# Rescheduling of the attention pipeline stages, with the maxima addition and softmax normalisation moved to lighter engine work

A Trainium2 kernel in Tile, reviewed for correctness before it was run.

## The reference

~~~python
import numpy as np
import jax
import jax.numpy as jnp
def _softmax(x, axis=-1):
    return jax.nn.softmax(x, axis=axis)
def _gelu(x):
    return jax.nn.gelu(x, approximate=True)
def _silu(x):
    return jax.nn.silu(x)
def _sigmoid(x):
    return jax.nn.sigmoid(x)
def _layernorm(x, axis=-1, eps=1e-05):
    m = jnp.mean(x, axis=axis, keepdims=True)
    v = jnp.var(x, axis=axis, keepdims=True)
    return (x - m) / jnp.sqrt(v + eps)
def _scatter_add(tgt, idx, src, axis=0):
    return tgt.at[idx].add(src)
def _segment_sum(src, seg, n):
    return jax.ops.segment_sum(src, seg, n)
kernel_name = 'mk_seq_postln_d1_jaxref_r4_981e43'
def setup_inputs(seed: int=0):
    np.random.seed(seed)
    _w = jnp.asarray
    def _L0_attn_setup():
        import jax, jax.numpy as jnp
        import numpy as np
        import math
        N_HEAD = 16
        def _causal_attn(q, k, v):
            d_k = q.shape[-1]
            s = jnp.einsum('bhqd,bhkd->bhqk', q, k) / math.sqrt(d_k)
            L, S = (q.shape[-2], k.shape[-2])
            mask = jnp.tril(jnp.ones((L, S), dtype=bool))
            s = jnp.where(mask, s, -jnp.inf)
            a = jax.nn.softmax(s, axis=-1)
            return jnp.einsum('bhqk,bhkd->bhqd', a, v)
        key = jax.random.key(seed)
        ks = jax.random.split(key, 8)
        B, T, C = (2, 512, 256)
        scale = 0.02
        return {'x': jax.random.normal(ks[0], (B, T, C), dtype=jnp.float32), 'W_attn': jax.random.normal(ks[1], (C, 2 * C), dtype=jnp.float32) * scale, 'b_attn': jnp.zeros((2 * C,), dtype=jnp.float32), 'W_k2': jax.random.normal(ks[2], (C, C), dtype=jnp.float32) * scale, 'b_k2': jnp.zeros((C,), dtype=jnp.float32), 'W_proj': jax.random.normal(ks[3], (C, C), dtype=jnp.float32) * scale, 'b_proj': jnp.zeros((C,), dtype=jnp.float32)}
    _L0_attn_in = _L0_attn_setup()
    def _L0_ffn_setup():
        import jax, jax.numpy as jnp
        import numpy as np
        NUM_EXPERTS = 8
        HIDDEN = 256
        INTER = 256
        BATCH = 2
        SEQ = 256
        TOP_K = 2
        SWIGLU_ALPHA = 1.702
        LIMIT = 7.0
        def _grouped_mm(x, w, expert_ids):
            onehot = jax.nn.one_hot(expert_ids, w.shape[0], dtype=x.dtype)
            y_all = jnp.einsum('tk,ekn->etn', x, w)
            return jnp.einsum('te,etn->tn', onehot, y_all)
        def _gpt_oss_swiglu(x):
            gate = jnp.minimum(x[..., ::2], LIMIT)
            up = jnp.clip(x[..., 1::2], -LIMIT, LIMIT)
            glu = gate * jax.nn.sigmoid(gate * SWIGLU_ALPHA)
            return (up + 1.0) * glu
        key = jax.random.key(seed)
        ks = jax.random.split(key, 7)
        hidden_states = jax.random.normal(ks[0], (BATCH, SEQ, HIDDEN), jnp.float32)
        router_indices = jax.random.randint(ks[1], (BATCH * SEQ, TOP_K), 0, NUM_EXPERTS)
        routing_weights = jax.nn.softmax(jax.random.normal(ks[2], (BATCH * SEQ, NUM_EXPERTS), jnp.float32), axis=-1)
        scale = 0.02
        gate_up_proj = jax.random.normal(ks[3], (NUM_EXPERTS, HIDDEN, 2 * INTER), jnp.float32) * scale
        gate_up_proj_bias = jax.random.normal(ks[4], (NUM_EXPERTS, 2 * INTER), jnp.float32) * scale
        down_proj = jax.random.normal(ks[5], (NUM_EXPERTS, INTER, HIDDEN), jnp.float32) * scale
        down_proj_bias = jax.random.normal(ks[6], (NUM_EXPERTS, HIDDEN), jnp.float32) * scale
        return {'hidden_states': hidden_states, 'router_indices': router_indices, 'routing_weights': routing_weights, 'gate_up_proj': gate_up_proj, 'gate_up_proj_bias': gate_up_proj_bias, 'down_proj': down_proj, 'down_proj_bias': down_proj_bias}
    _L0_ffn_in = _L0_ffn_setup()
    _d = {'L0_attn_x': _L0_attn_in['x'], 'L0_attn_W_attn': _L0_attn_in['W_attn'], 'L0_attn_b_attn': _L0_attn_in['b_attn'], 'L0_attn_W_k2': _L0_attn_in['W_k2'], 'L0_attn_b_k2': _L0_attn_in['b_k2'], 'L0_attn_W_proj': _L0_attn_in['W_proj'], 'L0_attn_b_proj': _L0_attn_in['b_proj'], 'L0_ffn_router_indices': _L0_ffn_in['router_indices'], 'L0_ffn_routing_weights': _L0_ffn_in['routing_weights'], 'L0_ffn_gate_up_proj': _L0_ffn_in['gate_up_proj'], 'L0_ffn_gate_up_proj_bias': _L0_ffn_in['gate_up_proj_bias'], 'L0_ffn_down_proj': _L0_ffn_in['down_proj'], 'L0_ffn_down_proj_bias': _L0_ffn_in['down_proj_bias']}
    _x0 = _d['L0_attn_x']
    _d['L0_attn_x'] = jax.random.normal(jax.random.fold_in(jax.random.key(seed), 1), (32, 512, 256), dtype=_x0.dtype)
    del _x0
    return _d
def reference(L0_attn_x, L0_attn_W_attn, L0_attn_b_attn, L0_attn_W_k2, L0_attn_b_k2, L0_attn_W_proj, L0_attn_b_proj, L0_ffn_router_indices, L0_ffn_routing_weights, L0_ffn_gate_up_proj, L0_ffn_gate_up_proj_bias, L0_ffn_down_proj, L0_ffn_down_proj_bias):
    def _L0_attn_ref(x, W_attn, b_attn, W_k2, b_k2, W_proj, b_proj):
        import jax, jax.numpy as jnp
        import numpy as np
        import math
        N_HEAD = 16
        def _causal_attn(q, k, v):
            d_k = q.shape[-1]
            s = jnp.einsum('bhqd,bhkd->bhqk', q, k) / math.sqrt(d_k)
            L, S = (q.shape[-2], k.shape[-2])
            mask = jnp.tril(jnp.ones((L, S), dtype=bool))
            s = jnp.where(mask, s, -jnp.inf)
            a = jax.nn.softmax(s, axis=-1)
            return jnp.einsum('bhqk,bhkd->bhqd', a, v)
        B, T, C = x.shape
        H = N_HEAD
        d = C // H
        qk = x @ W_attn + b_attn
        q, k = (qk[..., :C], qk[..., C:])
        q = q.reshape(B, T, H, d).transpose(0, 2, 1, 3)
        k = k.reshape(B, T, H, d).transpose(0, 2, 1, 3)
        v = x.reshape(B, T, H, d).transpose(0, 2, 1, 3)
        y = _causal_attn(q, k, v)
        e = v[:, :, 1:, :] - y[:, :, :-1, :]
        k2 = (x[:, :-1] @ W_k2 + b_k2).reshape(B, T - 1, H, d).transpose(0, 2, 1, 3)
        q2 = q[:, :, 1:, :]
        y2 = _causal_attn(q2, k2, e)
        y2 = jnp.concatenate([jnp.zeros_like(y2[:, :, :1, :]), y2], axis=2)
        def proj(t):
            return t.transpose(0, 2, 1, 3).reshape(B, T, C) @ W_proj + b_proj
        return proj(y) + proj(y2)
    def _L0_ffn_ref(hidden_states, router_indices, routing_weights, gate_up_proj, gate_up_proj_bias, down_proj, down_proj_bias):
        import jax, jax.numpy as jnp
        import numpy as np
        NUM_EXPERTS = 8
        HIDDEN = 256
        INTER = 256
        BATCH = 2
        SEQ = 256
        TOP_K = 2
        SWIGLU_ALPHA = 1.702
        LIMIT = 7.0
        def _grouped_mm(x, w, expert_ids):
            onehot = jax.nn.one_hot(expert_ids, w.shape[0], dtype=x.dtype)
            y_all = jnp.einsum('tk,ekn->etn', x, w)
            return jnp.einsum('te,etn->tn', onehot, y_all)
        def _gpt_oss_swiglu(x):
            gate = jnp.minimum(x[..., ::2], LIMIT)
            up = jnp.clip(x[..., 1::2], -LIMIT, LIMIT)
            glu = gate * jax.nn.sigmoid(gate * SWIGLU_ALPHA)
            return (up + 1.0) * glu
        B = hidden_states.shape[0]
        H = hidden_states.shape[-1]
        x = hidden_states.reshape(-1, H)
        M = x.shape[0]
        top_k = router_indices.shape[1]
        num_experts = gate_up_proj.shape[0]
        topk_weights = jnp.take_along_axis(routing_weights, router_indices, axis=1)
        flat_experts = router_indices.reshape(-1)
        sort_idx = jnp.argsort(flat_experts)
        sorted_pos = sort_idx // top_k
        expert_sorted = flat_experts[sort_idx]
        grouped = x[sorted_pos]
        gate_up = _grouped_mm(grouped, gate_up_proj, expert_sorted)
        gate_up = gate_up + gate_up_proj_bias[expert_sorted]
        inter = _gpt_oss_swiglu(gate_up)
        down = _grouped_mm(inter, down_proj, expert_sorted)
        down = down + down_proj_bias[expert_sorted]
        down = down * topk_weights.reshape(-1)[sort_idx][:, None]
        out = jnp.zeros((M, H), x.dtype).at[sorted_pos].add(down)
        return out.reshape(B, -1, H)
    x = L0_attn_x
    x = _layernorm(x + _L0_attn_ref(x, L0_attn_W_attn, L0_attn_b_attn, L0_attn_W_k2, L0_attn_b_k2, L0_attn_W_proj, L0_attn_b_proj), axis=-1)
    x = _layernorm(x + _L0_ffn_ref(x, L0_ffn_router_indices, L0_ffn_routing_weights, L0_ffn_gate_up_proj, L0_ffn_gate_up_proj_bias, L0_ffn_down_proj, L0_ffn_down_proj_bias), axis=-1)
    return x
_drawn_inputs = setup_inputs
def setup_inputs(seed=0):
    import zlib
    import numpy as np
    out = dict(_drawn_inputs(seed))
    spreads = {'L0_attn_b_attn': (0.0, 0.8), 'L0_attn_b_k2': (0.0, 2.0), 'L0_attn_b_proj': (0.0, 0.1)}
    factors = {'L0_attn_W_attn': 8.0,
     'L0_attn_W_k2': 8.0,
     'L0_ffn_routing_weights': 8.0,
     'L0_ffn_gate_up_proj': 8.0,
     'L0_ffn_gate_up_proj_bias': 29.498,
     'L0_ffn_down_proj': 8.0,
     'L0_ffn_down_proj_bias': 200.0}
    for name, (base, spread) in spreads.items():
        noise = np.random.default_rng([zlib.crc32(name.encode()), seed]).standard_normal(out[name].shape)
        drawn = base * np.exp(spread * noise) if base else spread * noise
        out[name] = jnp.asarray(drawn.astype(out[name].dtype))
    for name, factor in factors.items():
        out[name] = (out[name] * factor).astype(out[name].dtype)
    return out
~~~

## The kernel before

This version passed the check below.

~~~python
from contextlib import ExitStack
import concourse.bass as bass
import concourse.tile as tile
from concourse import mybir
from concourse.masks import make_identity
from concourse._compat import with_exitstack
F32 = mybir.dt.float32
BF16 = mybir.dt.bfloat16
I32 = mybir.dt.int32
AF = mybir.ActivationFunctionType
ALU = mybir.AluOpType
AX = mybir.AxisListType
P = 128
HD = 16
HS = 32
GH = 4
NH2 = 2
EPS = 1e-5
NEG = -3.0e38
ALPHA = 1.702
LIMIT = 7.0
@with_exitstack
def block_kernel(
    ctx: ExitStack,
    tc: tile.TileContext,
    x: bass.AP,
    xT: bass.AP,
    w_qkk2: bass.AP,
    b_qkk2: bass.AP,
    w_proj: bass.AP,
    b_proj: bass.AP,
    idx: bass.AP,
    rw: bass.AP,
    w_gu: bass.AP,
    b_gu: bass.AP,
    w_dn: bass.AP,
    b_dn: bass.AP,
    out: bass.AP,
):
    nc = tc.nc
    B, T, C = x.shape
    NB = T // P
    NC = C // P
    NG = C // (GH * HD)
    E = w_gu.shape[0]
    NF = w_gu.shape[3] // P
    M = idx.shape[0]
    assert M == T, "the experts' tokens are those of the first sequence"
    ctx.enter_context(tc.manual_schedule(engines={mybir.EngineType.PE}))
    const = ctx.enter_context(tc.tile_pool(name="const", bufs=1))
    seq = ctx.enter_context(tc.tile_pool(name="seq", bufs=2))
    grp = ctx.enter_context(tc.tile_pool(name="grp", bufs=3))
    work = ctx.enter_context(tc.tile_pool(name="work", bufs=2))
    small = ctx.enter_context(tc.tile_pool(name="small", bufs=4))
    psum = ctx.enter_context(tc.tile_pool(name="psum", bufs=4, space=bass.MemoryType.PSUM))
    def bank2(name):
        return psum.tile([P, 2, T], F32, tag="ps", name=name)
    wq_sb = const.tile([P, 3, NC, C], F32, name="wq_sb")
    for m in range(3):
        for c in range(NC):
            nc.sync.dma_start(
                wq_sb[:, m, c].rearrange("p (h d) -> p h d", d=HD),
                w_qkk2[m, c * P : (c + 1) * P].rearrange("p (h s) -> p h s", s=HS)[:, :, 0:HD],
            )
    bq_sb = const.tile([P, 3, NG], F32, name="bq_sb")
    nc.sync.dma_start(bq_sb, b_qkk2)
    bp_qk = const.tile([P, 3, NG // 2], F32, name="bp_qk")
    for h in range(2 * GH):
        nc.sync.dma_start(
            bp_qk[HD * h : HD * (h + 1)],
            b_qkk2[HS * (h % GH) : HS * (h % GH) + HD, :, h // GH :: 2],
        )
    q_t = [const.tile([P, T], F32, name=f"q_t{i}") for i in range(4)]
    kk_t = [const.tile([P, 2, T], F32, name=f"kk_t{i}") for i in range(6)]
    wp_sb = const.tile([P, NC, C], F32, name="wp_sb")
    nc.scalar.dma_start(wp_sb, w_proj.rearrange("(c p) f -> p c f", p=P))
    bp_sb = const.tile([P, C], F32, name="bp_sb")
    nc.scalar.dma_start(bp_sb, b_proj.broadcast_to([P, C]))
    bp2 = const.tile([P, C], F32, name="bp2")
    nc.vector.tensor_add(bp2, bp_sb, bp_sb)
    ident = const.tile([P, P], F32, name="ident")
    make_identity(nc, ident)
    mhalf = const.tile([P, NB], F32, name="mhalf")
    nc.gpsimd.memset(mhalf, -0.5)
    pick = const.tile([P, NB, P], BF16, name="pick")
    hide = const.tile([P, NB, 4, P], BF16, name="hide")
    nc.gpsimd.memset(pick, 0.0)
    nc.gpsimd.memset(hide, 0.0)
    for r in range(GH):
        rows = slice(HS * r, HS * (r + 1))
        for c in range(NB):
            nc.gpsimd.affine_select(
                pick[rows, c], pick[rows, c], pattern=[[-1, P]], compare_op=ALU.not_equal, fill=1.0,
                base=HS * c, channel_multiplier=1,
            )
            for k in range(4):
                nc.gpsimd.affine_select(
                    hide[rows, c, k], hide[rows, c, k], pattern=[[-1, P]], compare_op=ALU.is_ge, fill=NEG,
                    base=HS * c - k // 2, channel_multiplier=1,
                )
        nc.gpsimd.memset(hide[HS * r : HS * r + 1, 0, 3, 0:1], 0.0)
    v_pad = const.tile([P, NB, NG * GH, HS], F32, name="v_pad")
    e_pad = const.tile([P, NB, NG * GH, HS], F32, name="e_pad")
    for t in (v_pad, e_pad):
        nc.gpsimd.memset(t, 1.0)
    mx = [const.tile([P, NB, GH, HS], F32, name=f"mx{i}") for i in range(2)]
    for t in mx:
        nc.vector.memset(t, 0.0)
    zero = mx[0].rearrange("p n h s -> p (n h s)")
    for t in q_t:
        nc.scalar.activation(t, zero, AF.Identity, bias=bq_sb[:, 0, 0:1])
    for t in kk_t:
        for m in range(2):
            nc.scalar.activation(t[:, m], zero, AF.Identity, bias=bq_sb[:, 1 + m, 0:1])
    seqs = {}
    groups = {}
    def load(b):
        s = seqs[b] = {}
        s["xT"] = seq.tile([P, NC, T], F32, tag="xT", name=f"xT{b}")
        nc.sync.dma_start(s["xT"], xT[b].rearrange("(c p) t -> p c t", p=P))
        s["x"] = seq.tile([P, NB, C], F32, tag="x", name=f"x{b}")
        nc.sync.dma_start(s["x"], x[b].rearrange("(n p) c -> p n c", p=P))
    def load_next(b):
        s = seqs[b]
        s["xs"] = seq.tile([P, NB, C], F32, tag="xs", name=f"xs{b}")
        nc.sync.dma_start(s["xs"][:, 0 : NB - 1], x[b, 1 : T - P + 1].rearrange("(n p) c -> p n c", p=P))
        nc.sync.dma_start(s["xs"][0 : P - 1, NB - 1], x[b, T - P + 1 : T])
        nc.sync.dma_start(s["xs"][P - 1 : P, NB - 1], x[b, T - 1 : T])
    def prepare(n):
        b, g = divmod(n, NG)
        s = seqs[b]
        heads = slice(g * GH, (g + 1) * GH)
        nc.gpsimd.tensor_copy(
            v_pad[:, :, heads, 0:HD], s["x"].rearrange("p n (h d) -> p n h d", d=HD)[:, :, heads]
        )
    def project(two, m):
        b, half = divmod(two, NG // 2)
        ps = bank2(f"pj{two}_{m}")
        for c in range(NC):
            nc.tensor.matmul(
                ps[:, 0], wq_sb[:, m, c, half * P : (half + 1) * P], seqs[b]["xT"][:, c], start=(c == 0), stop=(c == NC - 1)
            )
        pk = work.tile([P, T], F32, tag=f"half{(two + m) % 2}", name=f"pk{two}_{m}", bufs=1)
        nc.scalar.activation(pk, ps[:, 0], AF.Identity, bias=bp_qk[:, m, half : half + 1])
        for k in range(2):
            n = 2 * two + k
            d = groups.setdefault(n, {})
            if m == 0:
                t = d["q"] = q_t[n % len(q_t)]
            else:
                d["kk"] = kk_t[n % len(kk_t)]
                t = d["kk"][:, m - 1]
            for h in range(GH):
                r = (GH * k + h) * HD
                nc.sync.dma_start(t[HS * h : HS * h + HD], pk[r : r + HD])
    units = [
        ([(3, 0, 1, 0)], 3, 1, (0, 1)),
        ([(2, 0, 1, 0), (0, 0, 1, 3)], 2, 1, (0, 2)),
        ([(1, 0, 2, 0)], 1, 2, (1, 3)),
        ([(3, 1, 1, 0)], 3, 1, (2, 3)),
        ([(2, 1, 1, 0), (0, 1, 1, 3)], 2, 1, (2, 4)),
    ]
    def maxima(n, u, pair):
        d = groups[n]
        parts, first, step, kinds = units[u]
        ps = bank2(f"sm{n}_{u}_{pair}")
        blocks = ps.rearrange("p h (k c) -> p h k c", c=P)
        heads = [(hh, slice(HS * (NH2 * pair + hh), HS * (NH2 * pair + hh + 1))) for hh in range(NH2)]
        for c in range(NB):
            for hh, rows in heads:
                nc.tensor.matmul(
                    blocks[:, hh, first::step, HS * c :],
                    pick[rows, c],
                    hide[rows, c, kinds[0] : kinds[1], HS * c :],
                    start=(c == 0),
                    stop=False,
                )
        for i, a, na, at in parts:
            nk = (i + 1) * P
            view = ps[:, :, at * P : at * P + na * nk].rearrange("p h (a k) -> p h a k", k=nk)
            order = [slice(i * P, nk), slice(0, i * P)] if i else [slice(0, P)]
            for keys in order:
                for hh, rows in heads:
                    nc.tensor.matmul(
                        view[:, hh, :, keys],
                        d["q"][rows, i * P : (i + 1) * P],
                        d["kk"][rows, a : a + na, keys],
                        start=False,
                        stop=(at == parts[-1][3] and keys == order[-1]),
                    )
        for i, a, na, at in parts:
            nk = (i + 1) * P
            view = ps[:, :, at * P : at * P + na * nk].rearrange("p h (a k) -> p h a k", k=nk)
            to = mx[n % 2][:, i, NH2 * pair : NH2 * (pair + 1), HD + a : HD + a + na]
            nc.vector.tensor_reduce(to, view, AX.X, ALU.max)
    def augment(n):
        d = groups[n]
        ps = bank2(f"mt{n}")
        for i in range(NB):
            nc.tensor.transpose(
                ps[:, 0, i * P : (i + 1) * P], mx[n % 2][:, i].rearrange("p h s -> p (h s)"), ident
            )
        d["qm"] = grp.tile([P, T], F32, tag="qm", name=f"qm{n}")
        nc.vector.tensor_add(d["qm"], ps[:, 0], d["q"])
    banks = [
        [(0, 2, 0), (1, 2, 2)],
        [(1, 0, 0)],
        [(1, 1, 0), (1, 3, 3)],
        [(0, 0, 0)],
        [(0, 1, 0), (0, 3, 3)],
    ]
    def scores(n, u, pair):
        parts = [p for p in banks[u] if 0 <= n - p[0] < n_all]
        if not parts:
            return
        ps = bank2(f"sc{n}_{u}_{pair}")
        pt = work.tile([P, NH2, T], F32, tag=f"pt{u}", name=f"pt{n}_{u}_{pair}")
        for a, j, at in parts:
            d = groups[n - a]
            nq = T - j * P
            d["pt", a, j, pair] = pt[:, :, at * P : at * P + nq]
            for hh in range(NH2):
                rows = slice(HS * (NH2 * pair + hh), HS * (NH2 * pair + hh + 1))
                nc.tensor.matmul(
                    ps[:, hh, at * P : at * P + nq],
                    d["kk"][rows, a, j * P : (j + 1) * P],
                    d["qm"][rows, j * P :],
                    start=True,
                    stop=True,
                )
        lo = parts[0][2] * P
        hi = parts[-1][2] * P + T - parts[-1][1] * P
        nc.scalar.activation(pt[:, :, lo:hi], ps[:, :, lo:hi], AF.Exp, scale=HD**-0.5)
        for a, j, at in parts:
            diag = pt[:, :, at * P : (at + 1) * P]
            nc.gpsimd.affine_select(
                diag, diag, pattern=[[0, NH2], [1, P]], compare_op=ALU.is_ge, fill=0.0, base=-a, channel_multiplier=-1
            )
    def values(n, a):
        b, g = divmod(n, NG)
        d = groups[n]
        vals = (v_pad, e_pad)[a]
        ps = bank2(f"av{n}_{a}")
        for j in range(NB):
            for h in range(GH):
                nc.tensor.matmul(
                    ps[HS * h : HS * (h + 1), 0, j * P :],
                    vals[:, j, g * GH + h, :],
                    d["pt", a, j, h // NH2][:, h % NH2],
                    start=(j == 0),
                    stop=(j == NB - 1),
                )
        avs = d["avs", a] = work.tile([P, T], F32, tag="avs", name=f"avs{n}_{a}")
        nc.scalar.copy(avs, ps[:, 0])
    def normalize(n, a):
        b, g = divmod(n, NG)
        d, s = groups[n], seqs[b]
        ps = bank2(f"yt{n}_{a}")
        for i in range(NB):
            nc.tensor.transpose(ps[:, 0, i * P : (i + 1) * P], d["avs", a][:, i * P : (i + 1) * P], ident)
        got = ps[:, 0].rearrange("p (n h s) -> p n h s", h=GH, s=HS)
        den = small.tile([P, NB, GH], F32, tag="den", name=f"den{n}_{a}")
        nc.vector.tensor_scalar_max(den, got[:, :, :, HD], 1e-30)
        rden = small.tile([P, NB, GH], F32, tag="rden", name=f"rden{n}_{a}")
        nc.vector.reciprocal(rden, den)
        rb = rden.unsqueeze(3).to_broadcast([P, NB, GH, HD])
        cols = slice(g * GH * HD, (g + 1) * GH * HD)
        def heads(t):
            return t[:, :, cols].rearrange("p n (h d) -> p n h d", d=HD)
        if a == 0:
            if g == 0:
                s["y"] = seq.tile([P, NB, C], F32, tag="y", name=f"y{b}")
            nc.vector.tensor_mul(heads(s["y"]), got[:, :, :, 0:HD], rb)
            nc.gpsimd.tensor_sub(e_pad[:, :, g * GH : (g + 1) * GH, 0:HD], heads(s["xs"]), heads(s["y"]))
        else:
            y2 = work.tile([P, NB, GH * HD], F32, tag="y2", name=f"y2_{n}")
            nc.vector.tensor_mul(y2.rearrange("p n (h d) -> p n h d", d=HD), got[:, :, :, 0:HD], rb)
            nc.gpsimd.tensor_add(s["y"][:, :, cols], s["y"][:, :, cols], y2)
            groups.pop(n)
    def norm(t, name):
        mv = small.tile([P, NB, 2], F32, tag="mv", name=f"mv{name}")
        for i in range(NB):
            stats = small.tile([P, nc.vector.BN_STATS_DIM], F32, tag="stats", name=f"st{name}_{i}")
            nc.vector.bn_stats(stats, t[:, i])
            nc.vector.bn_aggr(mv[:, i], stats)
        rstd = small.tile([P, NB], F32, tag="rstd", name=f"rs{name}")
        nc.gpsimd.tensor_scalar_add(rstd, mv[:, :, 1], EPS)
        nc.gpsimd.tensor_tensor(rstd, rstd, mhalf, ALU.pow)
        for i in range(NB):
            nc.vector.tensor_scalar(t[:, i], t[:, i], mv[:, i, 0:1], rstd[:, i : i + 1], ALU.subtract, ALU.mult)
    def second_norm(b, t):
        norm(t, f"b{b}")
        nc.sync.dma_start(out[b].rearrange("(n p) c -> p n c", p=P), t)
    def turn(b):
        s = seqs[b]
        s["xr"] = seq.tile([P, NB, C], F32, tag="xr", name=f"xr{b}", bufs=1)
        nc.sync.dma_start(s["xr"], x[b].rearrange("(n p) c -> p n c", p=P))
        nc.gpsimd.tensor_add(s["xr"], s["xr"], bp2.unsqueeze(1).to_broadcast([P, NB, C]))
        ysT = s["ysT"] = work.tile([P, NC, T], F32, tag="ysT", name=f"ysT{b}", bufs=1)
        ps = bank2(f"ys{b}")
        for c in range(NC):
            for i in range(NB):
                nc.tensor.transpose(ps[:, c, i * P : (i + 1) * P], s["y"][:, i, c * P : (c + 1) * P], ident)
        nc.scalar.copy(ysT, ps)
    def attended(b, half):
        s = seqs[b]
        if half == 0:
            pool = seq if b else const
            s["h"] = pool.tile([P, NB, C], F32, tag="h" if b else "h0", name=f"h{b}")
        ps = bank2(f"po{b}_{half}")
        two = slice(2 * half, 2 * half + 2)
        for i in range(2):
            for c in range(NC):
                nc.tensor.matmul(
                    ps[:, 0, i * C : (i + 1) * C],
                    s["ysT"][:, c, (2 * half + i) * P : (2 * half + i + 1) * P],
                    wp_sb[:, c],
                    start=(c == 0),
                    stop=(c == NC - 1),
                )
        nc.vector.tensor_add(
            s["h"][:, two], ps[:, 0].rearrange("p (i c) -> p i c", c=C), s["xr"][:, two]
        )
        if b:
            twice_normed(b, half)
        elif half:
            norm(s["h"], f"a{b}")
    def twice_normed(b, half):
        t = seqs[b]["h"]
        mv = small.tile([P, 2, 2], F32, tag="mv2", name=f"mv{b}_{half}")
        for k in range(2):
            stats = small.tile([P, nc.vector.BN_STATS_DIM], F32, tag="stats", name=f"st{b}_{half}_{k}")
            nc.vector.bn_stats(stats, t[:, 2 * half + k])
            nc.vector.bn_aggr(mv[:, k], stats)
        r = small.tile([P, 2], F32, tag="r2", name=f"r{b}_{half}")
        nc.gpsimd.tensor_scalar(r, mv[:, :, 1], 1.0 + EPS, EPS * EPS, ALU.mult, ALU.add)
        nc.gpsimd.tensor_tensor(r, r, mhalf[:, 0:2], ALU.pow)
        for k in range(2):
            i = 2 * half + k
            nc.gpsimd.tensor_scalar(t[:, i], t[:, i], mv[:, k, 0:1], r[:, k : k + 1], ALU.subtract, ALU.mult)
        if half:
            nc.sync.dma_start(out[b].rearrange("(n p) c -> p n c", p=P), t)
            seqs.pop(b)
    moe = {}
    def route():
        ids = const.tile([P, NB, 2], I32, name="ids")
        nc.gpsimd.dma_start(ids, idx.rearrange("(n p) k -> p n k", p=P))
        idf = const.tile([P, NB, 2], F32, name="idf")
        nc.vector.tensor_copy(idf, ids)
        rws = const.tile([P, NB, E], F32, name="rws")
        nc.gpsimd.dma_start(rws, rw.rearrange("(n p) e -> p n e", p=P))
        num = const.tile([P, E], I32, name="num")
        nc.gpsimd.iota(num, pattern=[[1, E]], base=0, channel_multiplier=0)
        numf = const.tile([P, E], F32, name="numf")
        nc.vector.tensor_copy(numf, num)
        wt = moe["w"] = const.tile([P, NB, E], F32, name="wt")
        hit = const.tile([P, NB, E], F32, name="hit")
        for i in range(NB):
            nc.vector.tensor_scalar(hit[:, i], numf, idf[:, i, 0:1], None, ALU.is_equal)
            nc.vector.scalar_tensor_tensor(wt[:, i], numf, idf[:, i, 1:2], hit[:, i], ALU.is_equal, ALU.add)
        nc.vector.tensor_mul(wt, wt, rws)
        moe["b_gu"] = const.tile([P, E, 2, NF], F32, name="b_gu_sb")
        nc.gpsimd.dma_start(moe["b_gu"], b_gu)
        moe["ones"] = const.tile([1, P], F32, name="ones")
        nc.vector.memset(moe["ones"], 1.0)
        moe["acc"] = const.tile([P, NB, C], F32, name="acc")
    def turn_tokens():
        moe["xT"] = const.tile([P, NC, T], F32, name="x1T")
        ps = bank2("x1T_ps")
        for c in range(NC):
            for i in range(NB):
                nc.tensor.transpose(ps[:, c, i * P : (i + 1) * P], seqs[0]["h"][:, i, c * P : (c + 1) * P], ident)
        nc.vector.tensor_copy(moe["xT"], ps)
    def load_expert(e):
        gu = moe["gu", e] = seq.tile([P, NC, 2, NF * P], F32, tag="gu", name=f"gu{e}")
        nc.sync.dma_start(gu, w_gu[e].rearrange("(c p) k f -> p c k f", p=P))
        dn = moe["dn", e] = seq.tile([P, NF, C], F32, tag="dn", name=f"dn{e}", bufs=1)
        nc.sync.dma_start(dn, w_dn[e].rearrange("(f p) c -> p f c", p=P))
        bd = moe["b_dn", e] = seq.tile([1, C], F32, tag="bd", name=f"bd{e}")
        nc.sync.dma_start(bd, b_dn[:, e])
    def hidden(e, f):
        if f == 0:
            moe["h", e] = work.tile([P, NF, T], F32, tag="hid", name=f"hid{e}", bufs=1)
        ps = bank2(f"gu{e}_{f}")
        half = []
        for k in range(2):
            for c in range(NC):
                nc.tensor.matmul(
                    ps[:, k],
                    moe["gu", e][:, c, k, f * P : (f + 1) * P],
                    moe["xT"][:, c],
                    start=(c == 0),
                    stop=(c == NC - 1),
                )
        for k in range(2):
            t = work.tile([P, T], F32, tag=f"half{k}", name=f"hf{e}_{f}_{k}", bufs=1)
            nc.vector.tensor_scalar(t, ps[:, k], moe["b_gu"][:, e, k, f : f + 1], LIMIT, ALU.add, ALU.min)
            half.append(t)
        gate, up = half
        sig = work.tile([P, T], F32, tag="sig", name=f"sig{e}_{f}", bufs=1)
        nc.scalar.activation(sig, gate, AF.Sigmoid, scale=ALPHA)
        nc.gpsimd.tensor_mul(sig, sig, gate)
        nc.vector.tensor_scalar(up, up, -LIMIT, 1.0, ALU.max, ALU.add)
        nc.gpsimd.tensor_mul(moe["h", e][:, f], sig, up)
    def down(e):
        ps = bank2(f"dn{e}").rearrange("p b (i c) -> p (b i) c", c=C)
        for i in range(NB):
            nc.tensor.matmul(ps[:, i], moe["ones"], moe["b_dn", e], start=True, stop=False)
            for f in range(NF):
                nc.tensor.matmul(
                    ps[:, i], moe["h", e][:, f, i * P : (i + 1) * P], moe["dn", e][:, f], start=False, stop=(f == NF - 1)
                )
        for i in range(NB):
            nc.vector.scalar_tensor_tensor(
                moe["acc"][:, i],
                ps[:, i],
                moe["w"][:, i, e : e + 1],
                (moe["acc"] if e else seqs[0]["h"])[:, i],
                ALU.mult,
                ALU.add,
            )
    n_all = B * NG
    first_expert = 2 * NG + 2
    def step(n):
        ready = lambda k: 0 <= k < n_all
        rest = [[] for _ in units]
        b, r = divmod(n, NG)
        if r == 1 and b + 1 < B:
            load(b + 1)
        if r == 3 and b + 1 < B:
            load_next(b + 1)
        if ready(n):
            prepare(n)
        if ready(n - 1):
            rest[0].append(lambda: augment(n - 1))
        if ready(n - 3):
            rest[0].append(lambda: normalize(n - 3, 0))
            rest[3].append(lambda: values(n - 3, 1))
            rest[4].append(lambda: normalize(n - 3, 1))
        two = n // 2 + 1
        if ready(2 * two):
            for m, s in [(0, 4)] if n % 2 == 0 else [(1, 1), (2, 4)]:
                rest[s].append(lambda m=m: project(two, m))
        if ready(n - 2):
            rest[4].append(lambda: values(n - 2, 0))
        b, r = divmod(n - 4, NG)
        if r == NG - 1 and 0 <= b < B:
            rest[2].append(lambda: turn(b))
        b2, r2 = divmod(n - 5, NG)
        if r2 == NG - 1 and 0 <= b2 < B:
            rest[1].append(lambda: attended(b2, 0))
            rest[2].append(lambda: attended(b2, 1))
        e = n - first_expert
        if e == -1:
            rest[4] += [route, turn_tokens, lambda: load_expert(0)]
        if 0 <= e < E:
            if e + 1 < E:
                load_expert(e + 1)
            rest[1].append(lambda: hidden(e, 0))
            rest[2].append(lambda: hidden(e, 1))
            rest[4].append(lambda: down(e))
        if e == E:
            rest[4].append(lambda: second_norm(0, moe["acc"]))
        for s in range(len(units)):
            for pair in range(2):
                scores(n - 2, s, 1 - pair)
                if ready(n):
                    maxima(n, s, pair)
            for f in rest[s]:
                f()
    load(0)
    load_next(0)
    for m in range(3):
        project(0, m)
    for n in range(max(n_all + 5, first_expert + E + 1)):
        step(n)
def kernel(
    L0_attn_x,
    L0_attn_W_attn,
    L0_attn_b_attn,
    L0_attn_W_k2,
    L0_attn_b_k2,
    L0_attn_W_proj,
    L0_attn_b_proj,
    L0_ffn_router_indices,
    L0_ffn_routing_weights,
    L0_ffn_gate_up_proj,
    L0_ffn_gate_up_proj_bias,
    L0_ffn_down_proj,
    L0_ffn_down_proj_bias,
):
    import numpy as np
    import concourse.bacc as bacc
    from concourse.bass_utils import run_bass_kernel_spmd
    x = np.asarray(L0_attn_x)
    B, T, C = x.shape
    NH = C // HD
    def heads_apart(w):
        w = w.reshape(*w.shape[:-1], NH, HD)
        pad = np.zeros((*w.shape[:-1], HS - HD), w.dtype)
        w = np.concatenate([w, pad], axis=-1)
        return w.reshape(*w.shape[:-2], NH * HS)
    w_attn, w_k2 = np.asarray(L0_attn_W_attn), np.asarray(L0_attn_W_k2)
    b_attn, b_k2 = np.asarray(L0_attn_b_attn), np.asarray(L0_attn_b_k2)
    w_qkk2 = np.stack([heads_apart(w) for w in (w_attn[:, :C], w_attn[:, C:], w_k2)])
    b_qkk2 = np.stack([heads_apart(v) for v in (b_attn[:C], b_attn[C:], b_k2)])
    by_head = b_qkk2.reshape(3, NH, HS)
    by_head[1, :, HD] = -1.0
    by_head[2, :, HD + 1] = -1.0
    b_qkk2 = b_qkk2.reshape(3, -1, P).transpose(2, 0, 1)
    gu, gub = np.asarray(L0_ffn_gate_up_proj), np.asarray(L0_ffn_gate_up_proj_bias)
    E, I = gu.shape[0], gu.shape[2] // 2
    w_gu = gu.reshape(E, C, I, 2).transpose(0, 1, 3, 2)
    b_gu = gub.reshape(E, I // P, P, 2).transpose(2, 0, 3, 1)
    arrays = {
        "x": x,
        "xT": x.transpose(0, 2, 1),
        "w_qkk2": w_qkk2,
        "b_qkk2": b_qkk2,
        "w_proj": L0_attn_W_proj,
        "b_proj": np.asarray(L0_attn_b_proj).reshape(1, C),
        "idx": L0_ffn_router_indices,
        "rw": L0_ffn_routing_weights,
        "w_gu": w_gu,
        "b_gu": b_gu,
        "w_dn": L0_ffn_down_proj,
        "b_dn": np.asarray(L0_ffn_down_proj_bias).reshape(1, E, C),
    }
    arrays = {f"in_{k}": np.ascontiguousarray(v) for k, v in arrays.items()}
    nc = bacc.Bacc("TRN2", target_bir_lowering=False, num_devices=1)
    args = [
        nc.dram_tensor(k, a.shape, mybir.dt.from_np(a.dtype), kind="ExternalInput").ap() for k, a in arrays.items()
    ]
    out = nc.dram_tensor("out_0", (B, T, C), F32, kind="ExternalOutput").ap()
    with tile.TileContext(nc) as tc:
        block_kernel(tc, *args, out)
    r = run_bass_kernel_spmd(nc, [arrays], core_ids=[0])
    return r.results[0]["out_0"]
~~~

## The change

The change evens out engine load in a software-pipelined attention and expert block. It moves `augment`, `project` and the two halves of `attended` to other slots of a step, starts the experts one step later, and reorders mask and value matmuls. It also takes work off the Vector engine: the addition of maxima to the queries becomes a Scalar copy plus a GpSimd add. The floor on the softmax denominator is dropped, and the one row with no keys is cleared afterwards.

~~~diff
--- before.py
+++ after.py
@@ -165,9 +165,9 @@
         parts, first, step, kinds = units[u]
         ps = bank2(f"sm{n}_{u}_{pair}")
         blocks = ps.rearrange("p h (k c) -> p h k c", c=P)
         heads = [(hh, slice(HS * (NH2 * pair + hh), HS * (NH2 * pair + hh + 1))) for hh in range(NH2)]
-        for c in range(NB):
+        for c in (0, *range(NB - 1, 0, -1)):
             for hh, rows in heads:
                 nc.tensor.matmul(
                     blocks[:, hh, first::step, HS * c :],
                     pick[rows, c],
@@ -200,9 +200,10 @@
             nc.tensor.transpose(
                 ps[:, 0, i * P : (i + 1) * P], mx[n % 2][:, i].rearrange("p h s -> p (h s)"), ident
             )
         d["qm"] = grp.tile([P, T], F32, tag="qm", name=f"qm{n}")
-        nc.vector.tensor_add(d["qm"], ps[:, 0], d["q"])
+        nc.scalar.copy(d["qm"], ps[:, 0])
+        nc.gpsimd.tensor_add(d["qm"], d["qm"], d["q"])
     banks = [
         [(0, 2, 0), (1, 2, 2)],
         [(1, 0, 0)],
         [(1, 1, 0), (1, 3, 3)],
@@ -240,16 +241,17 @@
         b, g = divmod(n, NG)
         d = groups[n]
         vals = (v_pad, e_pad)[a]
         ps = bank2(f"av{n}_{a}")
-        for j in range(NB):
+        order = [0, 2, 1, 3] if a == 0 else [0, 1, 3, 2]
+        for j in order:
             for h in range(GH):
                 nc.tensor.matmul(
                     ps[HS * h : HS * (h + 1), 0, j * P :],
                     vals[:, j, g * GH + h, :],
                     d["pt", a, j, h // NH2][:, h % NH2],
-                    start=(j == 0),
-                    stop=(j == NB - 1),
+                    start=(j == order[0]),
+                    stop=(j == order[-1]),
                 )
         avs = d["avs", a] = work.tile([P, T], F32, tag="avs", name=f"avs{n}_{a}")
         nc.scalar.copy(avs, ps[:, 0])
     def normalize(n, a):
@@ -258,12 +260,10 @@
         ps = bank2(f"yt{n}_{a}")
         for i in range(NB):
             nc.tensor.transpose(ps[:, 0, i * P : (i + 1) * P], d["avs", a][:, i * P : (i + 1) * P], ident)
         got = ps[:, 0].rearrange("p (n h s) -> p n h s", h=GH, s=HS)
-        den = small.tile([P, NB, GH], F32, tag="den", name=f"den{n}_{a}")
-        nc.vector.tensor_scalar_max(den, got[:, :, :, HD], 1e-30)
         rden = small.tile([P, NB, GH], F32, tag="rden", name=f"rden{n}_{a}")
-        nc.vector.reciprocal(rden, den)
+        nc.vector.reciprocal(rden, got[:, :, :, HD])
         rb = rden.unsqueeze(3).to_broadcast([P, NB, GH, HD])
         cols = slice(g * GH * HD, (g + 1) * GH * HD)
         def heads(t):
             return t[:, :, cols].rearrange("p n (h d) -> p n h d", d=HD)
@@ -274,8 +274,9 @@
             nc.gpsimd.tensor_sub(e_pad[:, :, g * GH : (g + 1) * GH, 0:HD], heads(s["xs"]), heads(s["y"]))
         else:
             y2 = work.tile([P, NB, GH * HD], F32, tag="y2", name=f"y2_{n}")
             nc.vector.tensor_mul(y2.rearrange("p n (h d) -> p n h d", d=HD), got[:, :, :, 0:HD], rb)
+            nc.gpsimd.memset(y2[0:1, 0], 0.0)
             nc.gpsimd.tensor_add(s["y"][:, :, cols], s["y"][:, :, cols], y2)
             groups.pop(n)
     def norm(t, name):
         mv = small.tile([P, NB, 2], F32, tag="mv", name=f"mv{name}")
@@ -419,9 +420,9 @@
                 ALU.mult,
                 ALU.add,
             )
     n_all = B * NG
-    first_expert = 2 * NG + 2
+    first_expert = 2 * NG + 3
     def step(n):
         ready = lambda k: 0 <= k < n_all
         rest = [[] for _ in units]
         b, r = divmod(n, NG)
@@ -431,26 +432,28 @@
             load_next(b + 1)
         if ready(n):
             prepare(n)
         if ready(n - 1):
-            rest[0].append(lambda: augment(n - 1))
+            rest[3].append(lambda: augment(n - 1))
         if ready(n - 3):
             rest[0].append(lambda: normalize(n - 3, 0))
             rest[3].append(lambda: values(n - 3, 1))
             rest[4].append(lambda: normalize(n - 3, 1))
         two = n // 2 + 1
         if ready(2 * two):
-            for m, s in [(0, 4)] if n % 2 == 0 else [(1, 1), (2, 4)]:
+            for m, s in [(0, 1)] if n % 2 == 0 else [(1, 1), (2, 2)]:
                 rest[s].append(lambda m=m: project(two, m))
         if ready(n - 2):
             rest[4].append(lambda: values(n - 2, 0))
         b, r = divmod(n - 4, NG)
         if r == NG - 1 and 0 <= b < B:
             rest[2].append(lambda: turn(b))
         b2, r2 = divmod(n - 5, NG)
         if r2 == NG - 1 and 0 <= b2 < B:
-            rest[1].append(lambda: attended(b2, 0))
-            rest[2].append(lambda: attended(b2, 1))
+            rest[2].append(lambda: attended(b2, 0))
+        b3, r3 = divmod(n - 6, NG)
+        if r3 == NG - 1 and 0 <= b3 < B:
+            rest[0].append(lambda: attended(b3, 1))
         e = n - first_expert
         if e == -1:
             rest[4] += [route, turn_tokens, lambda: load_expert(0)]
         if 0 <= e < E:
@@ -471,9 +474,9 @@
     load(0)
     load_next(0)
     for m in range(3):
         project(0, m)
-    for n in range(max(n_all + 5, first_expert + E + 1)):
+    for n in range(max(n_all + 6, first_expert + E + 1)):
         step(n)
 def kernel(
     L0_attn_x,
     L0_attn_W_attn,
~~~

## The check

The check is the build for the chip, then a run in the instruction-level simulator with its race detector on. The run must end, and the outputs must be finite and agree with the reference within bounds. The ways it can end:

A. it passes
B. a data race: two accesses to the same memory (SBUF, PSUM or DRAM) that nothing orders, a PSUM bank conflict among them
C. a semaphore race: a wait that different increments can meet, or an increment or clear that is not ordered with a wait and can change what the wait sees
D. deadlock or hang: instructions wait on each other for ever, whether the build finds the cycle, the simulator stops, or the run times out
E. NaN or inf turns up in an output or on the way
F. wrong values: finite, but they differ from the reference by more than the check allows
G. a read of memory that was never written or still holds another tile's data, or an access out of bounds
H. the build refuses the kernel: no space, an operand or instruction that the hardware rules do not allow, or a check of the builder such as low-precision accumulation
I. the chip stops the program with an error

## The review, before the run

**Query buffers, the least trusted place.** `q_t` is a ring of four const tiles, picked by `q_t[n % len(q_t)]`. It has no pool rotation, so only program order protects a tile.

- Group g's queries are written by `project`. They are read by `maxima(g)` in step g and by `augment(g)` in step g+1.
- In an even step n, `two = n // 2 + 1`, so `project(two, 0)` fills groups n+2 and n+3. Group n+3 uses slot (n+3)%4 = (n-1)%4, which still holds group n-1.
- Before, `augment(n - 1)` ran in `rest[0]` and `project(two, 0)` in `rest[4]`, so the read came first.
- Now `[(0, 1)] if n % 2 == 0` puts the projection in `rest[1]`, and `rest[3].append(lambda: augment(n - 1))` puts the read after it.

Step 2 shows it. `project(2, 0)` sends groups 4 and 5 into `q_t[0]` and `q_t[1]`. Later in that step `augment(1)` runs `nc.gpsimd.tensor_add(d["qm"], d["qm"], d["q"])` with `d["q"]` equal to `q_t[1]`, so it reads group 5.

Tile orders this read after the DMA, as traced. There is therefore no race, just the wrong data.

The fault recurs for every odd group from 1 to 123. With `NG` = 4, group n+3 is the same heads in the next sequence. Half the heads of sequences 0 to 30 attend with the next sequence's queries.

The subtracted maximum is constant per query and cancels in the softmax. The result is a finite softmax of the wrong queries. From the input scales, scaled scores have a standard deviation near 7 to 9. A mismatched maximum should leave exponents around 60 at worst, below fp32 overflow near 88. The projected error is a few tenths against a unit-variance output, far beyond any plausible bound.

**Zero denominator.** For a=1, query 0 has every key cleared by `affine_select` with `base=-a`, so its denominator is 0. Without the 1e-30 floor, `reciprocal` gives inf and `tensor_mul` gives 0·inf = NaN in `y2` at partition 0, block 0. `nc.gpsimd.memset(y2[0:1, 0], 0.0)` overwrites exactly those 64 columns before the add, so no NaN reaches `s["y"]`. A simulator that stops at any non-finite intermediate would object here; the stated condition concerns outputs. This is the main rival outcome.

**Checked and found safe.**

- `kk_t`: an odd step n writes groups n+1 and n+2, which reuse the slots of n-5 and n-4. The oldest reader in step n is group n-3.
- `mx`: `augment(n-1)` in step n precedes `maxima(n+1)`, the next writer of that buffer.
- `qm`, three slots: written in step n, read in steps n+1 and n+2. Its slot's earlier owner, group n-4, was last read in step n-1.
- `values` order: both orders start at j=0, which covers all 512 columns in each head's quadrant. By the Trainium skill's PSUM page, a starting matmul clears bits by bank and quadrant, so the four heads do not disturb each other and later j accumulate.
- Mask order (0, 3, 2, 1): c=0 still starts the bank, and the rest only add.
- Row-tiled heads still go to separate banks, `ps[:, 0]` and `ps[:, 1]`.
- `pt` slots: every reader precedes the next step's scores on PE.
- `ysT` and `xr`, one slot each: `turn(b)` is at step 4b+7, `attended` at 4b+8 and 4b+9, the next `turn` at 4b+11.
- Experts: `attended(0, 1)` is at step 9, and `turn_tokens` at step 10 `rest[4]`.
- Loop end: the last `attended(31, 1)` is at step 133, and the range is 134.
- Engine access: GpSimd's new instructions touch only SBUF; Scalar and Vector read PSUM.
- Slot waits: PSUM tiles are first written in PE order and their readers need only earlier work, so no cycle is seen.

Chances: A 3, B 2, C 1, D 3, E 24, F 63, G 2, H 2, I 0.

Forecast: F

## The result

The version produced NaN or inf.

~~~text
NonfiniteError: rden0_1_1330 has 64 nonfinite elements, 0.1953125%
~~~

## The repair

A later version passed the same check. Against the failing version:

~~~diff
--- before.py
+++ after.py
@@ -262,7 +262,12 @@
             nc.tensor.transpose(ps[:, 0, i * P : (i + 1) * P], d["avs", a][:, i * P : (i + 1) * P], ident)
         got = ps[:, 0].rearrange("p (n h s) -> p n h s", h=GH, s=HS)
         rden = small.tile([P, NB, GH], F32, tag="rden", name=f"rden{n}_{a}")
-        nc.vector.reciprocal(rden, got[:, :, :, HD])
+        sums = got[:, :, :, HD]
+        if a:
+            den = small.tile([P, NB, GH], F32, tag="den", name=f"den{n}")
+            nc.vector.tensor_scalar_max(den, sums, 1e-30)
+            sums = den
+        nc.vector.reciprocal(rden, sums)
         rb = rden.unsqueeze(3).to_broadcast([P, NB, GH, HD])
         cols = slice(g * GH * HD, (g + 1) * GH * HD)
         def heads(t):
@@ -275,7 +280,6 @@
         else:
             y2 = work.tile([P, NB, GH * HD], F32, tag="y2", name=f"y2_{n}")
             nc.vector.tensor_mul(y2.rearrange("p n (h d) -> p n h d", d=HD), got[:, :, :, 0:HD], rb)
-            nc.gpsimd.memset(y2[0:1, 0], 0.0)
             nc.gpsimd.tensor_add(s["y"][:, :, cols], s["y"][:, :, cols], y2)
             groups.pop(n)
     def norm(t, name):
@@ -440,7 +444,7 @@
             rest[4].append(lambda: normalize(n - 3, 1))
         two = n // 2 + 1
         if ready(2 * two):
-            for m, s in [(0, 1)] if n % 2 == 0 else [(1, 1), (2, 2)]:
+            for m, s in [(1, 2)] if n % 2 == 0 else [(0, 1), (2, 2)]:
                 rest[s].append(lambda m=m: project(two, m))
         if ready(n - 2):
             rest[4].append(lambda: values(n - 2, 0))
~~~

## Which parts matter

Each of these was run through the same check:

- only the part of the repair at lines 265 to 265 (from `nc.vector.reciprocal(rden, got[:, :, :, HD])`) of the failing version: gave wrong values ("output 0 (32, 512, 256): relative error 3.572e-01 (under 2e-2 is asked for); farthest at (0, 476, 196): 1.668614387512207 for -0.46994641423225403")
- only the part of the repair at lines 278 to 278 (from `nc.gpsimd.memset(y2[0:1, 0], 0.0)`) of the failing version: produced NaN or inf, as before
- only the part of the repair at lines 443 to 443 (from `for m, s in [(0, 1)] if n % 2 == 0 else [(1, 1), (2, 2)]:`) of the failing version: produced NaN or inf, as before
- the repair without its part at lines 265 to 265 (from `nc.vector.reciprocal(rden, got[:, :, :, HD])`) of the failing version: produced NaN or inf, as before
- the repair without its part at lines 278 to 278 (from `nc.gpsimd.memset(y2[0:1, 0], 0.0)`) of the failing version: passed the check
- the repair without its part at lines 443 to 443 (from `for m, s in [(0, 1)] if n % 2 == 0 else [(1, 1), (2, 2)]:`) of the failing version: gave wrong values ("output 0 (32, 512, 256): relative error 3.572e-01 (under 2e-2 is asked for); farthest at (0, 476, 196): 1.668614387512207 for -0.46994641423225403")

## Why

**The fault.** The change took away the floor on the softmax denominator and left `nc.vector.reciprocal(rden, got[:, :, :, HD])`. For the second attention (a=1) one denominator is exactly zero.

In `scores`, the diagonal block is masked with `base=-a, channel_multiplier=-1`, so a weight survives only where query − key − a ≥ 0. With a=1 and query 0 this is negative for every key, and all 128 weights become 0.0. Key blocks j ≥ 1 write columns from `j * P` on, so query 0 gets nothing from them. The column of ones in `e_pad` times zero weights sums to 0, and its reciprocal is inf.

**The message.** `rden0_1` is the name built from `rden{n}_{a}` with n=0 and a=1. It comes from `normalize(0, 1)`, which runs in `rest[4]` of step 3. Query 0 is partition 0 of block 0, so four entries of the [128, 4, 4] tile are inf, one for each head.

The tool counts 64, at 0.1953125%, which is 64 of 32768. That is the tile read through `rb`, broadcast 16 times: 4·16 of 2048·16. The count thus points to the operand of the `tensor_mul` into `y2`, before `nc.gpsimd.memset(y2[0:1, 0], 0.0)` can act. This is inferred from the numbers; the message does not name the instruction.

**A second fault.** In an even step n, `project(two, 0)` in `rest[1]` refills `q_t[(n+3) % 4]`, which is the slot of group n−1. `augment(n - 1)` then reads that slot in `rest[3]`. In step 2, group 5's queries replace group 1's in `q_t[1]`. The result is finite and wrong, so it shows only in the comparison with the reference.

**What the repair does.**

- Line 265 cures the reported failure. For a=1 the sum is raised to 1e-30, the reciprocal is finite, and 0 times it is 0, which is the zero row the reference asks for. For a=0 every query keeps at least its own key, and with its maximum subtracted the largest kept weight is near 1, so no floor is needed. The repair without this part gave NaN or inf.
- Line 443 cures the second fault. The queries are now projected in odd steps, into the slots of groups n−3 and n−2, which `augment(n - 1)` does not read. Key plane 0 moves to even steps. It may reuse the slot of group n−3, of which step n reads only plane 1. The repair without this part gave relative error 3.572e-01, and so did line 265 alone.
- Line 278 is cleanup. The repair without it passed, so the memset is harmless once the floor is back.

The reordered mask and value matmuls, the later slot of `augment` and the move of `attended` all stay in the passing version. The run of line 443 alone stopped on NaN or inf as before, so the memset alone does not satisfy the check.

**Not settled.** No printed line gives the position of the inf entries; query 0 follows from the code and the count. The number 1330 in the name is not explained.

## On a chip

By the code, the inf itself would do no lasting harm: the row of `y2` it spoils is exactly the one the memset overwrites before the add, so for this fault no objection other than the checker's is shown. Nothing shown says that the chip stops on inf, and no chip run is shown. The failing version would still give wrong results there, because the refilled query slot is an error in the program's order.

## The review in hindsight

The review named the cause and chose another letter. It derived the zero denominator, the inf from `reciprocal` and the overwritten row. It then ranked this second, at 24 against 63, with "A simulator that stops at any non-finite intermediate would object here; the stated condition concerns outputs." That leaned towards intermediates not being checked, although case E reads "in an output or on the way".

The second thing missed was order in time. The inf arises in step 3, while wrong values can be found only when the finished output is compared. With both faults judged real, the earlier stop should have decided the letter.

The analysis of the query ring was right: the run of line 265 alone gave wrong values with relative error 3.572e-01, and the review had projected "a few tenths".

## What to carry to other kernels

When a floor before a reciprocal is removed, look for rows whose sum is exactly zero, such as a query masked from every key. Clearing the result afterwards does not help where intermediates are checked for inf and an instruction has already read the inf as an operand. When stages of a software pipeline change slots, recount every hand-made ring: the part of a slot that a producer fills must not hold data that a later stage, of the same step or a later one, still reads. Where two faults are present, the one that stops the run comes before the one that only the final comparison shows.
